# A change to a kernel

A Trainium2 kernel in raw Bass. Each change is traced through the code before it is run; then its result is given, and at the end why.

## The inputs

The reference program's inputs, by name, type and shape:

~~~text
x: float32 [16, 112, 256]
ctx_1024: float32 [16, 375, 256]
L0_xattn_Wq: float32 [256, 256]
L0_xattn_bq: float32 [256]
L0_xattn_Wk: float32 [256, 256]
L0_xattn_bk: float32 [256]
L0_xattn_Wv: float32 [256, 256]
L0_xattn_bv: float32 [256]
L0_xattn_Wo: float32 [256, 256]
L0_xattn_bo: float32 [256]
L0_ffn_classifier_weight: float32 [40, 256]
L0_ffn_e_score_correction_bias: float32 [40]
L0_ffn_gate_up_proj: float32 [40, 256, 256]
L0_ffn_down_proj: float32 [32, 256, 128]
L1_xattn_Wq: float32 [256, 256]
L1_xattn_bq: float32 [256]
L1_xattn_Wk: float32 [256, 256]
L1_xattn_bk: float32 [256]
L1_xattn_Wv: float32 [256, 256]
L1_xattn_bv: float32 [256]
L1_xattn_Wp: float32 [256, 256]
L1_xattn_bp: float32 [256]
L1_ffn_w_gate: float32 [704, 256]
L1_ffn_w_up: float32 [704, 256]
L1_ffn_w_down: float32 [256, 704]
~~~

## The kernel

This version passes the check below. Parts that the changes do not touch are left out, as marked.

~~~python
import numpy as np
import concourse.bass as bass
from concourse import mybir
from contextlib import ExitStack
F32 = mybir.dt.float32
F16 = mybir.dt.float16
U32 = mybir.dt.uint32
ALU = mybir.AluOpType
ACT = mybir.ActivationFunctionType
AX_X = mybir.AxisListType.X
B, S, D = 16, 112, 256
M = 375
KC = 125
NJ = M // KC
H, HD = 16, 16
C2 = D // 128
PAIRS = H // 2
GT, GI = 4, 4
ER, EZ, TOPK, EI = 32, 8, 6, 128
ET = ER + EZ
ESCALE = 2.5
CH = 4
CB = B // CH
CT = CB * S
FI = 704
FCH = [128] * 5 + [64]
EPS = 1e-5
PRED = 1.0 - 2.0 ** -22
MAGIC = 1.5 * 2.0 ** 22
class Chain:
    def __init__(self, eng, sem):
        self.eng, self.sem, self.base, self.i, self.per, self.k = eng, sem, 0, None, 0, 0
    def enter(self, i, per):
        self.i, self.per, self.k = i, per, 0
    def leave(self, trips):
        assert self.k == self.per, f"{self.k} links in a pass, not {self.per}"
        self.base += trips * self.per
        self.i, self.k = None, 0
    def link(self, ins):
        ins.then_inc(self.sem, 1)
        self.k += 1
        if self.i is None:
            self.base += 1
            self.k = 0
            self.eng.wait_ge(self.sem, self.base)
        else:
            self.eng.wait_ge(self.sem, self.i * self.per + (self.base + self.k))
def build(nc, x, ctxT, attn, wc, ebias, wgu, wdn, fg, fu, fd, out):
    ctx = ExitStack()
    with ctx:
        def sb(name, shape, dt=F32):
            return ctx.enter_context(nc.sbuf_tensor(name, shape, dt))
        def sem(name):
            return ctx.enter_context(nc.semaphore(name))
        kscr = nc.dram_tensor("kscr", (B, 2, D, M), F16, kind="Internal").ap()
        qscr = nc.dram_tensor("qscr", (B, 2, D, S), F16, kind="Internal").ap()
        X = sb("X", [S, B * D])
# ... lines 58 to 79 left out
        Vx = [sb(f"Vx{p}", [128, NJ, H, 32]) for p in (0, 1)]
        Pr = [sb(f"Pr{p}", [128, NJ, H, S]) for p in (0, 1)]
        ext = sb("ext", [128, H])
        mm16 = sb("mm16", [128, 2 * H], F16)
# ... lines 84 to 87 left out
        On = sb("On", [128, C2, S])
        xT2 = sb("xT2", [128, C2, B * S])
        wc_sb = sb("wc_sb", [128, C2, ET])
        eb_sb = sb("eb_sb", [128, ET])
        W = sb("W", [128, B * ET])
        rt = sb("rt", [128, 8, ET])
        r8 = sb("r8", [128, 8])
        rs = sb("rs", [128, 4])
        wgu_sb = [sb(f"wgu{p}", [128, C2, 2 * EI]) for p in (0, 1)]
        wdn_sb = [sb(f"wdn{p}", [128, D]) for p in (0, 1)]
        gs = [sb(f"gs{p}", [128, CT]) for p in (0, 1)]
        hE = [sb(f"hE{p}", [128, CT]) for p in (0, 1)]
        wraw = sb("wraw", [128, 6 * D])
        fgT = sb("fgT", [128, C2, FI])
        fuT = sb("fuT", [128, C2, FI])
        fdT = sb("fdT", [128, 6, D])
        sg = sb("sg", [128, FI])
        hf = sb("hf", [128, FI])
        qh = sb("qh", [128, FI])
        xq = sb("xq", [128, D])
        xqT = sb("xqT", [128, C2, S])
        hT = sb("hT", [128, 6, S])
        rc6 = sb("rc6", [128, 96])
        amax = sb("amax", [128, 96])
        sc6 = sb("sc6", [128, 96])
        spare = Pr[0][:, :, :, :].rearrange("r j h q -> r (j h q)")
        qr, qc, wqu = (spare[:, 6 * D * n:6 * D * (n + 1)] for n in range(3))
        ps = ctx.enter_context(nc.psum_tensor("ps", [128, 8, 512], F32))
        s_w = sem("s_w")
        s_id = sem("s_id")
        s_ms = sem("s_ms")
        s_dch = sem("s_dch")
        s_mv = sem("s_mv")
# ... lines 121 to 130 left out
        s_vm, s_ve = sem("s_vm"), sem("s_ve")
        s_st, s_ex = sem("s_st"), sem("s_ex")
        s_av, s_on, s_ym, s_y = sem("s_av"), sem("s_on"), sem("s_ym"), sem("s_y")
        s_oe, s_to, s_oq, s_tn = sem("s_oe"), sem("s_to"), sem("s_oq"), sem("s_tn")
        s_rxn, s_rt, s_rxT, s_lg, s_lx, s_re = (sem(n) for n in ("s_rxn", "s_rt", "s_rxT", "s_lg", "s_lx", "s_re"))
        s_rT2, s_xe = sem("s_rT2"), sem("s_xe")
        s_ew = [sem(f"s_ew{p}") for p in (0, 1)]
        s_gu, s_si, s_he, s_yd, s_ya = (sem(n) for n in ("s_gu", "s_si", "s_he", "s_yd", "s_ya"))
        s_fw = sem("s_fw")
        s_fq, s_ft, s_fe = sem("s_fq"), sem("s_ft"), sem("s_fe")
        s_zm = sem("s_zm")
        s_zx, s_zt, s_zT = sem("s_zx"), sem("s_zt"), sem("s_zT")
        s_zg, s_zs, s_zh, s_zht, s_zhT, s_zd, s_zy = (sem(n) for n in (
            "s_zg", "s_zs", "s_zh", "s_zht", "s_zhT", "s_zd", "s_zy"))
        s_out = sem("s_out")
        block = ctx.enter_context(nc.Block())
        NW = 16 * (2 * 7 + 1 + 2)
        def kslot(s):
            return (0, 0, 1)[s]
        def qslot(s):
            return (0, 1, 0)[s]
        @block.sync
        def _(sp):
            for par in (0, 1):
                sp.sem_inc(s_kst[par], 16)
            sp.dma_start(X[:, :].rearrange("q (b d) -> q b d", b=B), x.rearrange("b q d -> q b d")).then_inc(s_w, 16)
            for l in (0, 1):
                a = attn[l]
                for dst, src in ((wq[l], a["wq"]), (wk[l], a["wk"]), (wv[l], a["wv"]), (wo[l], a["wo"])):
                    sp.dma_start(dst[:, :, :], src.rearrange("(c p) o -> p c o", p=128)).then_inc(s_w, 16)
                sp.dma_start(bqk[l][:, :], a["bqk"]).then_inc(s_w, 16)
                sp.dma_start(bv_sb[l][:, :], a["bv"]).then_inc(s_w, 16)
                sp.dma_start(bo_sb[l][:, :], a["bo"]).then_inc(s_w, 16)
            sp.dma_start(wc_sb[:, :, :], wc.rearrange("(c p) o -> p c o", p=128)).then_inc(s_w, 16)
            sp.dma_start(eb_sb[:, :], ebias.partition_broadcast(128)).then_inc(s_w, 16)
            for l in (0, 1):
                def load_ctx(b, par):
                    sp.dma_start(ctx_sb[par][:, :, :],
                                 ctxT[bass.ds(b, 1)].rearrange("b (c p) m -> p (b c) m", p=128)).then_inc(s_ctx[par], 16)
                def store_split(b, n, par):
                    for s_part in (s_kh, s_kl, s_qh, s_ql):
                        sp.wait_ge(s_part, n)
                    sp.dma_start(kscr[bass.ds(b, 1)].rearrange("b s (c p) m -> p (b s c) m", p=128),
                                 ksp[par][:, :, :, :].rearrange("p s c m -> p (s c) m")).then_inc(s_kst[par], 16)
                    sp.dma_start(qscr[bass.ds(b, 1)].rearrange("b s (c p) m -> p (b s c) m", p=128),
                                 qsp[par][:, :, :, :].rearrange("p s c m -> p (s c) m")).then_inc(s_kst[par], 16)
                if l == 1:
                    sp.wait_ge(s_moe, 1)
                for par in (0, 1):
                    load_ctx(par, par)
                with sp.Fori(0, B // 2 - 1) as i:
                    for par in (0, 1):
                        n = i * 2 + (B * l + par + 2)
# ... lines 184 to 190 left out
                def load_kq(b, par):
                    sp.dma_start(ctx_sb[par][:, :, :],
                                 ctxT[bass.ds(b, 1)].rearrange("b (c p) m -> p (b c) m", p=128)).then_inc(s_vc[par], 16)
                    for s in range(3):
                        kd = kscr[bass.ds(b, 1), kslot(s)].rearrange("b (p r) m -> r (b p) m", r=32)
                        sp.dma_start(Kp[par][32 * s:32 * s + 32, :, :], kd).then_inc(s_kq[par], 16)
                        for a in (0, 1):
                            qd = qscr[bass.ds(b, 1), qslot(s)].rearrange("b (p a r) m -> a r (b p) m", a=2, r=HD)[a]
                            r0 = 32 * s + HD * a
                            sp.dma_start(Qz[par][r0:r0 + HD, :, a, :], qd).then_inc(s_kq[par], 16)
                sp.wait_ge(s_mv, 7)
                def flatten(g, par):
                    sp.wait_ge(s_mT, g + 1)
                    for part in (0, 1):
                        sp.dma_start(Qz[par][96 + part:97 + part, :, :, :].rearrange("o p a q -> o (p a) q"),
                                     mT[H * part:H * part + H, :]).then_inc(s_fl, 16)
                load_kq(0, 0)
                load_kq(1, 1)
                flatten(B * l, 0)
                with sp.Fori(0, B // 2 - 1) as i:
                    for par in (0, 1):
                        flatten(i * 2 + (B * l + par + 1), 1 - par)
                        sp.wait_ge(s_av, i * 2 + (B * l + par + 3))
                        load_kq(i * 2 + (par + 2), par)
                flatten(B * l + B - 1, 1)
                if l == 0:
                    with sp.Fori(0, ER // 2) as i:
                        for par in (0, 1):
                            sp.wait_ge(s_yd, i * (2 * CH) + (CH * (par + 1)))
                            e = i * 2 + par
                            sp.dma_start(wgu_sb[par][:, :, :], wgu[bass.ds(e, 1)].rearrange(
                                "e (c p) o -> p (e c) o", p=128)).then_inc(s_ew[par], 16)
                            sp.dma_start(wdn_sb[par][:, :], wdn[bass.ds(e, 1)].rearrange(
                                "e p o -> p (e o)")).then_inc(s_ew[par], 16)
            for n, w in enumerate((fg, fu)):
                if n >= 1:
                    sp.wait_ge(s_fq, n)
                sp.dma_start(wraw[:, 0:5 * D].rearrange("p (t d) -> p t d", d=D),
                             w[0:640, :].rearrange("(t p) d -> p t d", p=128)).then_inc(s_fw, 16)
                sp.dma_start(wraw[0:64, 5 * D:6 * D], w[640:704, :]).then_inc(s_fw, 16)
            sp.wait_ge(s_fq, 2)
            sp.dma_start(wraw[:, 0:2 * FI].rearrange("p (t d) -> p t d", d=FI),
                         fd.rearrange("(t p) d -> p t d", p=128)).then_inc(s_fw, 16)
            with sp.Fori(0, B) as i:
                sp.wait_ge(s_zy, i + 1)
                sp.dma_start(out[bass.ds(i, 1)].rearrange("b q d -> q (b d)"), X[:, bass.ds(i * D, D)]).then_inc(s_out, 16)
            sp.wait_ge(s_out, 16 * B)
        @block.gpsimd
        def _(pool):
            nc.gpsimd.memset(ones[:, :], 1.0).then_inc(s_ms, 1)
            nc.gpsimd.memset(ident[:, :], 0.0).then_inc(s_id, 1)
            nc.gpsimd.memset(ident16[:, :], 0.0).then_inc(s_id, 1)
            pool.wait_ge(s_id, 2)
            for m in (ident, ident16):
                nc.gpsimd.affine_select(out=m[:, :], in_=m[:, :], compare_op=ALU.not_equal, fill=1.0, base=0,
                                        pattern=[[-1, 128]], channel_multiplier=1).then_inc(s_id, 1)
        @block.tensor
        def _(pe):
            mm = nc.tensor.matmul
            pe.wait_ge(s_w, NW)
            pe.wait_ge(s_id, 4)
            pe.wait_ge(s_ms, 1)
            pe.wait_ge(s_mv, 7)
            pe.sem_inc(s_km, 1)
            for start in (s_tx, s_kh, s_kl, s_qh, s_ql, s_oq, s_y, s_rT2):
                pe.sem_inc(start, 1)
            pe.sem_inc(s_av, 2)
            pe.sem_inc(s_mx, 2)
            pe.sem_inc(s_ex, 2)
            for l in (0, 1):
                g0 = B * l
                if l == 1:
                    pe.wait_ge(s_moe, 1)
                with pe.Fori(0, B // 2) as i:
                    for par in (0, 1):
                        n = i * 2 + (g0 + par + 1)
# ... lines 267 to 288 left out
                def score_rows(g, par, h):
                    pe.wait_ge(s_mx, g * H + (h + 1))
                    last = mm(ps[0:S, h % 2, 0:M], Qz[par][0:96, h // 2, h % 2, :], Kp[par][0:96, h // 2, :],
                              start=True, stop=True)
                    last.then_inc(s_sq, 1)
                def score_cols(g, par, t, j):
                    k = NJ * t + j
                    pe.wait_ge(s_ex, g * (NJ * GT) + (k + 1))
                    for u in (0, 1):
                        p = 2 * t + u
                        last = mm(ps[0:KC, 2 + k % 2, u * 2 * S:(u + 1) * 2 * S], Kp[par][0:98, p, j * KC:(j + 1) * KC],
                                  Qz[par][0:98, p, :, :].rearrange("r a q -> r (a q)"), start=True, stop=True)
                    last.then_inc(s_st, 1)
                def sum_values(g, par, t):
                    pe.wait_ge(s_ex, g * (NJ * GT) + (NJ * (t + 1) + 2))
                    if t == 0:
                        pe.wait_ge(s_ve, g * 2 + 2)
                        pe.wait_ge(s_oq, g + 1)
                    for j in range(NJ):
                        for q in range(GI):
                            h = GI * t + q
                            last = mm(ps[32 * q:32 * q + 32, 4, t * S:(t + 1) * S], Vx[par][0:KC, j, h, :],
                                      Pr[par][0:KC, j, h, :], start=(j == 0), stop=(j == NJ - 1))
                    if t == GT - 1:
                        last.then_inc(s_av, 1)
                def turn_sums(g):
                    pe.wait_ge(s_oe, g + 1)
                    for t in range(GT):
                        last = nc.tensor.transpose(ps[0:S, 4, 128 * t:128 * t + 128], Ot[:, t, :], ident[:, :])
                    last.then_inc(s_to, 1)
                def turn_values(g):
                    pe.wait_ge(s_oq, g + 2)
                    pe.wait_ge(s_y, g + 1)
                    for c in range(C2):
                        last = nc.tensor.transpose(ps[:, 7, D + S * c:D + S * (c + 1)], Oq[0:S, 128 * c:128 * c + 128],
                                                   ident[0:S, 0:S])
                    last.then_inc(s_tn, 1)
                def turn_maxima(g):
                    pe.wait_ge(s_mm, g + 1)
                    nc.tensor.transpose(ps[0:2 * H, 6, 256:256 + S // 2].bitcast(F16), mm16[0:S, :],
                                        ident16[0:S, 0:S]).then_inc(s_mt, 1)
                def project_values(g, par, n2):
                    pe.wait_ge(s_vc[par], n2)
                    pe.wait_ge(s_mT, g + 1)
                    for j in range(NJ):
                        for c in range(C2):
                            last = mm(ps[0:KC, 5 + j // 2, (j % 2) * D:(j % 2 + 1) * D],
                                      ctx_sb[par][:, c, j * KC:(j + 1) * KC], wv[l][:, c, :],
                                      start=(c == 0), stop=(c == C2 - 1))
                    last.then_inc(s_vm, 1)
                def project_out(g):
                    pe.wait_ge(s_on, g + 1)
                    mm(ps[0:S, 7, 0:D], ones[0:1, 0:S], bo_sb[l][0:1, :], start=True, stop=False)
                    for c in range(C2):
                        last = mm(ps[0:S, 7, 0:D], On[:, c, :], wo[l][:, c, :], start=False, stop=(c == C2 - 1))
                    last.then_inc(s_ym, 1)
# ... lines 345 to 373 left out
                with pe.Fori(0, B // 2 - 1) as i:
                    batch(i * 2 + (g0 + 1), 1, True, True, i * 16 + 16 * (half + 2))
                    batch(i * 2 + (g0 + 2), 0, True, True, i * 16 + 16 * (half + 2))
                batch(g0 + B - 1, 1, True, False, None)
                turn_values(g0 + B - 1)
                project_out(g0 + B - 1)
                if l == 0:
                    with pe.Fori(0, B // 2) as i:
                        for par in (0, 1):
                            n = i * 2 + (par + 1)
# ... lines 384 to 388 left out
                            last.then_inc(s_rt, 1)
                            pe.wait_ge(s_rxT, n)
                            for c in range(C2):
                                last = mm(ps[0:S, 2 + par, 0:ET], xT[par][:, c, :], wc_sb[:, c, :],
                                          start=(c == 0), stop=(c == C2 - 1))
                            last.then_inc(s_lg, 1)
                    pe.wait_ge(s_re, B)
                    pe.wait_ge(s_rT2, B + 1)
                    pe.sem_inc(s_yd, 2 * CH)
                    pe.sem_inc(s_he, 2)
                    def up(n, par, c):
                        k = c % 2
                        for half_, bank in ((0, 0), (1, 2)):
                            for q in range(C2):
                                last = mm(ps[:, bank + k, 0:CT], wgu_sb[par][:, q, EI * half_:EI * half_ + EI],
                                          xT2[:, q, c * CT:(c + 1) * CT], start=(q == 0), stop=(q == C2 - 1))
                        last.then_inc(s_gu, 1)
                    def down(n, par, c):
                        k = c % 2
                        pe.wait_ge(s_he, n + 3)
                        pe.wait_ge(s_ya, n + 1)
                        for v in range(CB):
                            last = mm(ps[0:S, 4 + 2 * k + v // 2, (v % 2) * D:(v % 2 + 1) * D],
                                      hE[k][:, v * S:(v + 1) * S], wdn_sb[par][:, :], start=True, stop=True)
                        last.then_inc(s_yd, 1)
                    with pe.Fori(0, ER // 2) as i:
                        for par in (0, 1):
                            pe.wait_ge(s_ew[par], i * 32 + 32)
                            for c in range(CH):
                                n = i * (2 * CH) + (par * CH + c)
                                pe.wait_ge(s_he, n + 1)
                                up(n, par, c)
                                if c >= 1:
                                    down(i * (2 * CH) + (par * CH + c - 1), par, c - 1)
                            down(i * (2 * CH) + (par * CH + CH - 1), par, CH - 1)
            k = 0
            for w, dst in ((0, fgT), (1, fuT), (2, fdT)):
                pe.wait_ge(s_fq, w + 1)
                for a in range(6 if w < 2 else 2):
                    for c in range(C2 if w < 2 else 6):
                        if k >= 2:
# ... lines 430 to 451 left out
            def ffn_down(i):
                pe.wait_ge(s_zh, i + 1)
                for c in range(6):
                    last = nc.tensor.transpose(ps[0:FCH[c], 5 + c // 3, (c % 3) * S:(c % 3 + 1) * S],
                                               qh[0:S, 128 * c:128 * c + FCH[c]], ident[0:S, 0:S])
                last.then_inc(s_zht, 1)
                pe.wait_ge(s_zhT, i * 3 + 3)
                for c in range(6):
                    last = mm(ps[0:S, 7, 0:D], hT[0:FCH[c], c, :], fdT[0:FCH[c], c, :], start=(c == 0), stop=(c == 5))
                last.then_inc(s_zd, 1)
# ... lines 462 to 467 left out
        def _(act):
            A = nc.scalar.activation
            for l in (0, 1):
                g0 = B * l
                if l == 0:
                    act.wait_ge(s_w, NW)
                else:
                    act.wait_ge(s_moe, 1)
                with act.Fori(0, B // 2) as i:
                    for par in (0, 1):
                        n = i * 2 + (g0 + par + 1)
                        act.wait_ge(s_tx, n + 1)
                        A(xT[par][:, :, :].rearrange("p c q -> p (c q)"), ps[:, 6 + par, 0:C2 * S], ACT.Copy).then_inc(s_xT, 1)
                        act.wait_ge(s_km, n + 1)
                        act.wait_ge(s_kst[par], i * 32 + (32 * (B // 2 * l) + 16))
                        for m in range(C2):
                            last = A(ksp[par][:, 0, m, :], ps[:, 2 * par + m, 0:M], ACT.Identity, bias=bqk[l][:, 2 + m:3 + m])
                        last.then_inc(s_kh, 1)
                        act.wait_ge(s_qm, n)
                        for m in range(C2):
                            last = A(qsp[par][:, 0, m, :], ps[:, 4 + par, m * S:(m + 1) * S], ACT.Identity,
# ... lines 489 to 491 left out
                def exps(g, par, t):
                    for j in range(NJ):
                        k = NJ * t + j
                        act.wait_ge(s_st, g * (NJ * GT) + (k + 1))
                        A(Pr[par][0:KC, j, GI * t:GI * t + GI, :].rearrange("r h q -> r (h q)"),
                          ps[0:KC, 2 + k % 2, 0:GI * S], ACT.Exp, scale=scale).then_inc(s_ex, 1)
                def values_out(g, par):
                    act.wait_ge(s_vm, g + 1)
                    A(Vx[par][0:KC, 0:2, :, 0:HD],
                      ps[0:KC, 5, :].rearrange("r (j h d) -> r j h d", j=2, d=HD), ACT.Copy).then_inc(s_ve, 1)
                    A(Vx[par][0:KC, 2, :, 0:HD], ps[0:KC, 6, 0:D].rearrange("r (h d) -> r h d", d=HD),
                      ACT.Copy).then_inc(s_ve, 1)
                def values_turned(g):
                    act.wait_ge(s_tn, g + 1)
                    for c in range(C2):
                        last = A(On[:, c, :], ps[:, 7, D + S * c:D + S * (c + 1)], ACT.Identity, bias=bv_sb[l][:, c:c + 1])
                    last.then_inc(s_on, 1)
                def batch(g, par, prev, more):
                    act.wait_ge(s_av, g + 1)
                    for t in range(GT):
                        exps(g, par, t)
                        if prev and t == 0:
                            values_turned(g - 1)
                    act.wait_ge(s_av, g + 3)
                    A(Ot[:, :, :].rearrange("r t q -> r (t q)"), ps[:, 4, 0:GT * S], ACT.Copy).then_inc(s_oe, 1)
                    if more:
                        values_out(g + 1, 1 - par)
                values_out(g0, 0)
                batch(g0, 0, False, True)
                with act.Fori(0, B // 2 - 1) as i:
                    batch(i * 2 + (g0 + 1), 1, True, True)
                    batch(i * 2 + (g0 + 2), 0, True, True)
                batch(g0 + B - 1, 1, True, False)
                values_turned(g0 + B - 1)
                if l == 0:
                    with act.Fori(0, B // 2) as i:
                        for par in (0, 1):
                            n = i * 2 + (par + 1)
                            act.wait_ge(s_rt, n)
                            A(xT[par][:, :, :].rearrange("p c q -> p (c q)"), ps[:, par, 0:C2 * S], ACT.Copy).then_inc(s_rxT, 1)
                            for c in range(C2):
                                last = A(xT2[:, c, bass.ds((i * 2 + par) * S, S)], ps[:, par, c * S:(c + 1) * S], ACT.Copy)
                            last.then_inc(s_rT2, 1)
                            act.wait_ge(s_lx, n)
                            A(rt[0:S, 1, :], rt[0:S, 0, :], ACT.Exp).then_inc(s_xe, 1)
                    with act.Fori(0, ER // 2) as i:
                        for c2 in range(2 * CH):
                            n = i * (2 * CH) + c2
                            k = c2 % 2
                            act.wait_ge(s_gu, n + 1)
                            act.wait_ge(s_he, n + 1)
                            A(gs[k][:, :], ps[:, k, 0:CT], ACT.Silu).then_inc(s_si, 1)
            k = 0
            for w, dst in ((0, fgT), (1, fuT), (2, fdT)):
                for a in range(6 if w < 2 else 2):
                    for c in range(C2 if w < 2 else 6):
                        act.wait_ge(s_ft, k + 1)
                        if w < 2:
                            o, r, n = dst[:, c, 128 * a:128 * a + FCH[a]], 128, FCH[a]
# ... lines 551 to 554 left out
            def gate(i):
                act.wait_ge(s_zt, i + 1)
                A(xqT[:, :, :].rearrange("p c q -> p (c q)"), ps[:, 4, 0:C2 * S], ACT.Copy).then_inc(s_zT, 1)
                act.wait_ge(s_zg, i + 1)
                A(sg[0:S, :].rearrange("p (a b) -> p a b", a=2), ps[0:S, 0:2, 0:FI // 2], ACT.Silu).then_inc(s_zs, 1)
            def turned(i):
                act.wait_ge(s_zht, i + 1)
                A(hT[:, 0:3, :].rearrange("p c q -> p (c q)"), ps[:, 5, 0:3 * S], ACT.Copy).then_inc(s_zhT, 1)
                A(hT[:, 3:5, :].rearrange("p c q -> p (c q)"), ps[:, 6, 0:2 * S], ACT.Copy).then_inc(s_zhT, 1)
                A(hT[0:64, 5, :], ps[0:64, 6, 2 * S:3 * S], ACT.Copy).then_inc(s_zhT, 1)
# ... lines 565 to 570 left out
        def _(dve):
            V = nc.vector
            ch = Chain(dve, s_dch)
            def hold():
                V.memset(junk[:, :], 0.0)
# ... lines 576 to 593 left out
            def layer_norm(b, dst):
                return V.tensor_scalar(dst[0:S, :], X[:, bass.ds(b * D, D)], mv[0:S, bass.ds(b * 2, 1)],
                                       rstd[0:S, bass.ds(b, 1)], ALU.subtract, ALU.mult)
# ... lines 597 to 616 left out
            dve.wait_ge(s_mv, 7)
            dve.wait_ge(s_w, NW)
            for l in (0, 1):
                g0 = B * l
                norms()
                def split_low(n, par):
                    dve.wait_ge(s_kh, n + 1)
                    for m in range(C2):
                        last = V.scalar_tensor_tensor(ksp[par][:, 1, m, :], ps[:, 2 * par + m, 0:M],
                                                      bqk[l][:, 2 + m:3 + m], ksp[par][:, 0, m, :], ALU.add, ALU.subtract)
                    last.then_inc(s_kl, 1)
                    dve.wait_ge(s_qh, n + 1)
                    for m in range(C2):
                        last = V.scalar_tensor_tensor(qsp[par][:, 1, m, :], ps[:, 4 + par, m * S:(m + 1) * S],
                                                      bqk[l][:, m:m + 1], qsp[par][:, 0, m, :], ALU.add, ALU.subtract)
                    last.then_inc(s_ql, 1)
# ... lines 633 to 644 left out
                def maxima(g, h0, h1):
                    for h in range(h0, h1):
                        dve.wait_ge(s_sq, g * H + (h + 1))
                        V.tensor_reduce(ext[0:S, h:h + 1], ps[0:S, h % 2, 0:M], AX_X, red).then_inc(s_mx, 1)
                def maxima_out(g):
                    dve.wait_ge(s_mx, g * H + (H + 2))
                    ch.link(V.tensor_scalar(mm16[0:S, 0:H], ext[0:S, :], -1.0, None, ALU.mult))
                    V.scalar_tensor_tensor(mm16[0:S, H:2 * H], ext[0:S, :], -1.0, mm16[0:S, 0:H],
                                           ALU.mult, ALU.subtract).then_inc(s_mm, 1)
                    dve.wait_ge(s_mt, g + 1)
                    if not (isinstance(g, int) and g == 0):
                        dve.wait_ge(s_fl, g * 32)
                    V.tensor_copy(mT[0:2 * H, :], ps[0:2 * H, 6, 256:256 + S // 2].bitcast(F16)).then_inc(s_mT, 1)
                def normalise(g):
                    dve.wait_ge(s_to, g + 1)
                    sums = ps[0:S, 4, :].rearrange("q (h e) -> q h e", e=32)
                    ch.link(V.reciprocal(den[0:S, :], sums[:, :, HD]))
                    V.tensor_tensor(Oq[0:S, :].rearrange("q (h d) -> q h d", d=HD), sums[:, :, 0:HD],
                                    den[0:S, :].rearrange("q (h o) -> q h o", o=1).broadcast_to([S, H, HD]),
                                    ALU.mult).then_inc(s_oq, 1)
                def residual(g, b):
                    dve.wait_ge(s_ym, g + 1)
                    xb = X[:, bass.ds(b * D, D)]
                    V.tensor_tensor(xb, xb, ps[0:S, 7, 0:D], ALU.add).then_inc(s_y, 1)
                def batch(g, b, prev, more):
                    if prev:
                        normalise(g - 1)
                    if more:
                        maxima(g + 1, 0, 10)
                    if prev:
                        residual(g - 1, b - 1)
                    if more:
                        maxima(g + 1, 10, H)
                        maxima_out(g + 1)
# ... lines 679 to 690 left out
                if l == 0:
                    norms()
                    with dve.Fori(0, B // 2) as i:
                        ch.enter(i, 2 * 20)
                        for par in (0, 1):
# ... lines 696 to 699 left out
                            ch.link(V.tensor_reduce(rs[0:S, 0:1], ps[0:S, 2 + par, 0:ET], AX_X, ALU.max))
                            V.tensor_scalar(lg, ps[0:S, 2 + par, 0:ET], rs[0:S, 0:1], None, ALU.subtract).then_inc(s_lx, 1)
                            dve.wait_ge(s_xe, n)
                            ch.link(V.tensor_reduce(rs[0:S, 1:2], p_, AX_X, ALU.add))
# ... lines 704 to 709 left out
                            ch.link(V.tensor_scalar(gt, bi, least, None, ALU.is_gt))
                            ch.link(V.tensor_reduce(rs[0:S, 2:3], gt, AX_X, ALU.add))
                            ch.link(V.tensor_scalar(eq, bi, least, None, ALU.is_equal))
                            src, step = eq, 1
                            while step < ET:
                                dst = (cu, c2)[(step.bit_length() - 1) % 2]
                                V.tensor_copy(dst[:, 0:step], src[:, 0:step])
                                ch.link(V.tensor_tensor(dst[:, step:ET], src[:, step:ET], src[:, 0:ET - step], ALU.add))
                                src, step = dst, 2 * step
                            ch.link(V.tensor_scalar(cu, src, rs[0:S, 2:3], float(TOPK), ALU.add, ALU.is_le))
                            ch.link(V.tensor_tensor(eq, eq, cu, ALU.mult))
                            ch.link(V.tensor_tensor(mk, gt, eq, ALU.add))
                            wb = W[0:S, bass.ds((i * 2 + par) * ET, ET)]
                            ch.link(V.scalar_tensor_tensor(wb, p_, ESCALE, mk, ALU.mult, ALU.mult))
                            ch.link(V.tensor_reduce(rs[0:S, 2:3], W[0:S, bass.ds((i * 2 + par) * ET + ER, EZ)], AX_X, ALU.add))
                            xb = X[:, bass.ds((i * 2 + par) * D, D)]
                            V.scalar_tensor_tensor(xb, xn[par][0:S, :], rs[0:S, 2:3], xb, ALU.mult, ALU.add).then_inc(s_re, 1)
                            dve.wait_ge(s_re, n)
                    ch.leave(B // 2)
                    def add_experts(n, e, c):
                        k = c % 2
                        dve.wait_ge(s_yd, n + (1 + 2 * CH))
                        for v in range(CB):
                            b = CB * c + v
                            xb = X[:, b * D:(b + 1) * D]
                            last = V.scalar_tensor_tensor(xb, ps[0:S, 4 + 2 * k + v // 2, (v % 2) * D:(v % 2 + 1) * D],
                                                          W[0:S, bass.ds(e + b * ET, 1)], xb, ALU.mult, ALU.add)
                        last.then_inc(s_ya, 1)
                    dve.sem_inc(s_ya, 2)
                    with dve.Fori(0, ER // 2) as i:
                        for par in (0, 1):
                            for c in range(CH):
                                n = i * (2 * CH) + (par * CH + c)
                                k = c % 2
                                dve.wait_ge(s_si, n + 1)
                                dve.wait_ge(s_yd, n + (2 * CH - 1))
                                V.tensor_tensor(hE[k][:, :], gs[k][:, :], ps[:, 2 + k, 0:CT], ALU.mult).then_inc(s_he, 1)
                                if c >= 1:
                                    add_experts(i * (2 * CH) + (par * CH + c - 1), i * 2 + par, c - 1)
                            add_experts(i * (2 * CH) + (par * CH + CH - 1), i * 2 + par, CH - 1)
                    dve.wait_ge(s_ya, ER * CH + 2)
                    V.memset(rs[:, 3:4], 0.0).then_inc(s_moe, 1)
            for w in range(3):
                dve.wait_ge(s_fw, (32, 64, 80)[w])
                if w >= 1:
                    dve.wait_ge(s_ft, (0, 12, 24)[w])
                quantise(128, wraw, wqu, (96, 96, 88)[w]).then_inc(s_fq, 1)
            dve.wait_ge(s_fe, 36)
            def quantise_x(i):
                ch.link(layer_norm(i, xn[0]))
                if not (isinstance(i, int) and i == 0):
                    dve.wait_ge(s_zt, i)
                quantise(S, xn[0], xq, D // 16).then_inc(s_zx, 1)
            def ffn(i, more):
                dve.wait_ge(s_zs, i + 1)
                hm = V.tensor_tensor(hf[0:S, :].rearrange("p (a b) -> p a b", a=2),
                                     sg[0:S, :].rearrange("p (a b) -> p a b", a=2), ps[0:S, 2:4, 0:FI // 2], ALU.mult)
                hm.then_inc(s_zm, 1)
                dve.wait_ge(s_zm, i + 1)
                quantise(S, hf, qh, FI // 16).then_inc(s_zh, 1)
                if more:
                    quantise_x(i + 2)
                dve.wait_ge(s_zd, i + 1)
                xb = X[:, bass.ds(i * D, D)]
                V.tensor_tensor(xb, xb, ps[0:S, 7, 0:D], ALU.add).then_inc(s_zy, 1)
            norms()
            quantise_x(0)
# ... lines 777 to 783 left out
def kernel(**inputs):
# ... lines 785 to 788 left out
    def give(name, a):
        a = np.ascontiguousarray(a)
        arrays[name] = a
        return nc.dram_tensor(name, a.shape, mybir.dt.from_np(a.dtype), kind="ExternalInput").ap()
    g = {k: np.asarray(v) for k, v in inputs.items()}
    attn = []
    for l, wo in ((0, "o"), (1, "p")):
        p = f"L{l}_xattn_"
        bias = np.stack([g[p + "bq"][:128], g[p + "bq"][128:], g[p + "bk"][:128], g[p + "bk"][128:]], axis=1)
        attn.append({"wq": give(f"wq_{l}", g[p + "Wq"].T), "wk": give(f"wk_{l}", g[p + "Wk"].T),
                     "wv": give(f"wv_{l}", g[p + "Wv"].T), "wo": give(f"wo_{l}", g[p + "W" + wo].T),
                     "bqk": give(f"bqk_{l}", bias), "bv": give(f"bv_{l}", g[p + "bv"].reshape(C2, 128).T),
                     "bo": give(f"bo_{l}", g[p + "b" + wo].reshape(1, D))})
    args = [give("x_in", g["x"]), give("ctxT", g["ctx_1024"].transpose(0, 2, 1)), attn,
            give("wc", g["L0_ffn_classifier_weight"].T), give("ebias", g["L0_ffn_e_score_correction_bias"]),
            give("wgu", g["L0_ffn_gate_up_proj"][:ER].transpose(0, 2, 1)),
            give("wdn", g["L0_ffn_down_proj"].transpose(0, 2, 1)),
            give("fg", g["L1_ffn_w_gate"]), give("fu", g["L1_ffn_w_up"]), give("fd", g["L1_ffn_w_down"])]
    out = nc.dram_tensor("out", (B, S, D), F32, kind="ExternalOutput").ap()
    build(nc, *args, out)
    r = run_bass_kernel_spmd(nc, [arrays], core_ids=[0])
    return r.results[0]["out"]
~~~

## The check

Each version is built for the chip and then run in the instruction-level simulator with its race detector on. The run must end, and the outputs must be finite and agree with the reference within bounds. A version can fail by a data race, a semaphore race, a deadlock, NaN or inf, wrong values, a read of memory that it has not written, or a refusal by the build. The simulator fills memory that was never written with NaN and refuses most reads of bytes that still belong to an earlier tile. The race detector takes semaphore waits and drains, with what follows from them, as order. Queue order serves between TensorE's matmuls and transposes, except in the row-tile case below; on another engine it does not order a compute instruction's write after an earlier compute instruction's read, whatever the distance. It also counts as data races, when nothing orders them, two engines on one PSUM bank and 32-partition quadrant, reads included; two matmuls from different row tiles of one tiling mode into one bank and quadrant; and two Pool instructions in which different Q7 cores both read or both write the same 16 partitions, the cores being counted from each operand's start partition. A wait on an engine's compute instruction covers its earlier compute instructions. Most reads of SBUF or PSUM bytes last written under another tensor's name are refused, padding included.

## Change 1, to the kernel above

~~~diff
--- before.py
+++ after.py
@@ -45,7 +45,15 @@
             self.eng.wait_ge(self.sem, self.base)
         else:
             self.eng.wait_ge(self.sem, self.i * self.per + (self.base + self.k))
-def build(nc, x, ctxT, attn, wc, ebias, wgu, wdn, fg, fu, fd, out):
+class Tally:
+    def __init__(self, eng, name):
+        self.eng, self.reg = eng, eng.alloc_register(name)
+        eng.reg_mov(self.reg, 0)
+    def now(self):
+        return self.eng.snap(self.reg, min_val=0, max_val=ER * CH)
+    def step(self, n=1):
+        self.eng.reg_add(self.reg, self.reg, n)
+def build(nc, x, ctxT, attn, wc, ebias, powers, wgu, wdn, fg, fu, fd, out):
     ctx = ExitStack()
     with ctx:
         def sb(name, shape, dt=F32):
@@ -95,8 +103,12 @@
         rs = sb("rs", [128, 4])
         wgu_sb = [sb(f"wgu{p}", [128, C2, 2 * EI]) for p in (0, 1)]
         wdn_sb = [sb(f"wdn{p}", [128, D]) for p in (0, 1)]
-        gs = [sb(f"gs{p}", [128, CT]) for p in (0, 1)]
-        hE = [sb(f"hE{p}", [128, CT]) for p in (0, 1)]
+        pow_sb = sb("pow_sb", [1, ER // 2])
+        onecol = sb("onecol", [128, 1])
+        used = sb("used", [128, CH * ER])
+        used1 = sb("used1", [1, CH * ER])
+        words = sb("words", [1, 2 * CH])
+        masks = sb("masks", [1, 2 * CH], U32)
         wraw = sb("wraw", [128, 6 * D])
         fgT = sb("fgT", [128, C2, FI])
         fuT = sb("fuT", [128, C2, FI])
@@ -111,6 +123,8 @@
         amax = sb("amax", [128, 96])
         sc6 = sb("sc6", [128, 96])
         spare = Pr[0][:, :, :, :].rearrange("r j h q -> r (j h q)")
+        hE = [[Pr[p][:, :, :, :].rearrange("r j h q -> r (j h q)")[:, c * CT:(c + 1) * CT] for c in range(CH)]
+              for p in (0, 1)]
         qr, qc, wqu = (spare[:, 6 * D * n:6 * D * (n + 1)] for n in range(3))
         ps = ctx.enter_context(nc.psum_tensor("ps", [128, 8, 512], F32))
         s_w = sem("s_w")
@@ -134,7 +148,9 @@
         s_oe, s_to, s_oq, s_tn = sem("s_oe"), sem("s_to"), sem("s_oq"), sem("s_tn")
         s_rxn, s_rt, s_rxT, s_lg, s_lx, s_re = (sem(n) for n in ("s_rxn", "s_rt", "s_rxT", "s_lg", "s_lx", "s_re"))
         s_rT2, s_xe = sem("s_rT2"), sem("s_xe")
-        s_ew = [sem(f"s_ew{p}") for p in (0, 1)]
+        s_gw = [sem(f"s_gw{p}") for p in (0, 1)]
+        s_dw = [sem(f"s_dw{p}") for p in (0, 1)]
+        s_us, s_uc, s_mk = sem("s_us"), sem("s_uc"), sem("s_mk")
         s_gu, s_si, s_he, s_yd, s_ya = (sem(n) for n in ("s_gu", "s_si", "s_he", "s_yd", "s_ya"))
         s_fw = sem("s_fw")
         s_fq, s_ft, s_fe = sem("s_fq"), sem("s_ft"), sem("s_fe")
@@ -144,11 +160,15 @@
             "s_zg", "s_zs", "s_zh", "s_zht", "s_zhT", "s_zd", "s_zy"))
         s_out = sem("s_out")
         block = ctx.enter_context(nc.Block())
-        NW = 16 * (2 * 7 + 1 + 2)
+        NW = 16 * (2 * 7 + 1 + 3)
         def kslot(s):
             return (0, 0, 1)[s]
         def qslot(s):
             return (0, 1, 0)[s]
+        def load_masks(eng):
+            eng.wait_ge(s_mk, 1)
+            return [[eng.value_load(masks[0:1, 2 * c + p:2 * c + p + 1], min_val=0, max_val=2 ** (ER // 2) - 1)
+                     for p in (0, 1)] for c in range(CH)]
         @block.sync
         def _(sp):
             for par in (0, 1):
@@ -163,6 +183,7 @@
                 sp.dma_start(bo_sb[l][:, :], a["bo"]).then_inc(s_w, 16)
             sp.dma_start(wc_sb[:, :, :], wc.rearrange("(c p) o -> p c o", p=128)).then_inc(s_w, 16)
             sp.dma_start(eb_sb[:, :], ebias.partition_broadcast(128)).then_inc(s_w, 16)
+            sp.dma_start(pow_sb[:, :], powers).then_inc(s_w, 16)
             for l in (0, 1):
                 def load_ctx(b, par):
                     sp.dma_start(ctx_sb[par][:, :, :],
@@ -214,14 +235,26 @@
                         load_kq(i * 2 + (par + 2), par)
                 flatten(B * l + B - 1, 1)
                 if l == 0:
-                    with sp.Fori(0, ER // 2) as i:
+                    def load_gate_up(e, par):
+                        sp.dma_start(wgu_sb[par][:, :, :], wgu[bass.ds(e, 1)].rearrange(
+                            "e (c p) o -> p (e c) o", p=128)).then_inc(s_gw[par], 16)
+                    def load_down(e, par):
+                        sp.dma_start(wdn_sb[par][:, :], wdn[bass.ds(e, 1)].rearrange(
+                            "e p o -> p (e o)")).then_inc(s_dw[par], 16)
+                    for par in (0, 1):
+                        load_gate_up(par, par)
+                        load_down(par, par)
+                    bits = load_masks(sp)
+                    passed = Tally(sp, "sp_passed")
+                    with sp.Fori(0, ER // 2 - 1) as i:
                         for par in (0, 1):
-                            sp.wait_ge(s_yd, i * (2 * CH) + (CH * (par + 1)))
-                            e = i * 2 + par
-                            sp.dma_start(wgu_sb[par][:, :, :], wgu[bass.ds(e, 1)].rearrange(
-                                "e (c p) o -> p (e c) o", p=128)).then_inc(s_ew[par], 16)
-                            sp.dma_start(wdn_sb[par][:, :], wdn[bass.ds(e, 1)].rearrange(
-                                "e p o -> p (e o)")).then_inc(s_ew[par], 16)
+                            e = i * 2 + (par + 2)
+                            passed.step(sum((bits[c][par] >> i & 1 for c in range(1, CH)), bits[0][par] >> i & 1))
+                            n = passed.now()
+                            sp.wait_ge(s_he, n + 2)
+                            load_gate_up(e, par)
+                            sp.wait_ge(s_ya, n + 2)
+                            load_down(e, par)
             for n, w in enumerate((fg, fu)):
                 if n >= 1:
                     sp.wait_ge(s_fq, n)
@@ -238,6 +271,7 @@
         @block.gpsimd
         def _(pool):
             nc.gpsimd.memset(ones[:, :], 1.0).then_inc(s_ms, 1)
+            nc.gpsimd.memset(onecol[:, :], 1.0).then_inc(s_ms, 1)
             nc.gpsimd.memset(ident[:, :], 0.0).then_inc(s_id, 1)
             nc.gpsimd.memset(ident16[:, :], 0.0).then_inc(s_id, 1)
             pool.wait_ge(s_id, 2)
@@ -249,7 +283,7 @@
             mm = nc.tensor.matmul
             pe.wait_ge(s_w, NW)
             pe.wait_ge(s_id, 4)
-            pe.wait_ge(s_ms, 1)
+            pe.wait_ge(s_ms, 2)
             pe.wait_ge(s_mv, 7)
             pe.sem_inc(s_km, 1)
             for start in (s_tx, s_kh, s_kl, s_qh, s_ql, s_oq, s_y, s_rT2):
@@ -392,35 +426,47 @@
                                 last = mm(ps[0:S, 2 + par, 0:ET], xT[par][:, c, :], wc_sb[:, c, :],
                                           start=(c == 0), stop=(c == C2 - 1))
                             last.then_inc(s_lg, 1)
-                    pe.wait_ge(s_re, B)
+                    pe.wait_ge(s_us, 1)
                     pe.wait_ge(s_rT2, B + 1)
-                    pe.sem_inc(s_yd, 2 * CH)
-                    pe.sem_inc(s_he, 2)
-                    def up(n, par, c):
-                        k = c % 2
-                        for half_, bank in ((0, 0), (1, 2)):
-                            for q in range(C2):
-                                last = mm(ps[:, bank + k, 0:CT], wgu_sb[par][:, q, EI * half_:EI * half_ + EI],
-                                          xT2[:, q, c * CT:(c + 1) * CT], start=(q == 0), stop=(q == C2 - 1))
-                        last.then_inc(s_gu, 1)
-                    def down(n, par, c):
-                        k = c % 2
-                        pe.wait_ge(s_he, n + 3)
-                        pe.wait_ge(s_ya, n + 1)
-                        for v in range(CB):
-                            last = mm(ps[0:S, 4 + 2 * k + v // 2, (v % 2) * D:(v % 2 + 1) * D],
-                                      hE[k][:, v * S:(v + 1) * S], wdn_sb[par][:, :], start=True, stop=True)
-                        last.then_inc(s_yd, 1)
-                    with pe.Fori(0, ER // 2) as i:
-                        for par in (0, 1):
-                            pe.wait_ge(s_ew[par], i * 32 + 32)
-                            for c in range(CH):
-                                n = i * (2 * CH) + (par * CH + c)
+                    mm(ps[0:1, 4, 0:CH * ER], onecol[0:S, :], used[0:S, :], start=True, stop=True).then_inc(s_uc, 1)
+                    for start in (s_he, s_ya):
+                        pe.sem_inc(start, 2)
+                    bits = load_masks(pe)
+                    ups_done, downs_done = Tally(pe, "pe_ups"), Tally(pe, "pe_downs")
+                    def ups(i, par, n16):
+                        pe.wait_ge(s_gw[par], n16)
+                        for c in range(CH):
+                            with pe.If(bits[c][par] >> i & 1):
+                                n = ups_done.now()
                                 pe.wait_ge(s_he, n + 1)
-                                up(n, par, c)
-                                if c >= 1:
-                                    down(i * (2 * CH) + (par * CH + c - 1), par, c - 1)
-                            down(i * (2 * CH) + (par * CH + CH - 1), par, CH - 1)
+                                for half_, bank in ((0, 0), (1, 2)):
+                                    for q in range(C2):
+                                        last = mm(ps[:, bass.ds((n & 1) + bank, 1), 0:CT],
+                                                  wgu_sb[par][:, q, EI * half_:EI * half_ + EI],
+                                                  xT2[:, q, c * CT:(c + 1) * CT], start=(q == 0), stop=(q == C2 - 1))
+                                last.then_inc(s_gu, 1)
+                                ups_done.step()
+                    def downs(i, par, n16):
+                        pe.wait_ge(s_dw[par], n16)
+                        for c in range(CH):
+                            with pe.If(bits[c][par] >> i & 1):
+                                n = downs_done.now()
+                                pe.wait_ge(s_he, n + 3)
+                                pe.wait_ge(s_ya, n + 1)
+                                for v in range(CB):
+                                    last = mm(ps[0:S, bass.ds((n & 1) * 2 + (4 + v // 2), 1), (v % 2) * D:(v % 2 + 1) * D],
+                                              hE[par][c][:, v * S:(v + 1) * S], wdn_sb[par][:, :], start=True, stop=True)
+                                last.then_inc(s_yd, 1)
+                                downs_done.step()
+                    ups(0, 0, 16)
+                    with pe.Fori(0, ER // 2 - 1) as i:
+                        ups(i, 1, i * 16 + 16)
+                        downs(i, 0, i * 16 + 16)
+                        ups(i + 1, 0, i * 16 + 32)
+                        downs(i, 1, i * 16 + 16)
+                    ups(ER // 2 - 1, 1, 8 * ER)
+                    downs(ER // 2 - 1, 0, 8 * ER)
+                    downs(ER // 2 - 1, 1, 8 * ER)
             k = 0
             for w, dst in ((0, fgT), (1, fuT), (2, fdT)):
                 pe.wait_ge(s_fq, w + 1)
@@ -534,13 +580,17 @@
                             last.then_inc(s_rT2, 1)
                             act.wait_ge(s_lx, n)
                             A(rt[0:S, 1, :], rt[0:S, 0, :], ACT.Exp).then_inc(s_xe, 1)
+                    bits = load_masks(act)
+                    silus_done = Tally(act, "act_silus")
                     with act.Fori(0, ER // 2) as i:
-                        for c2 in range(2 * CH):
-                            n = i * (2 * CH) + c2
-                            k = c2 % 2
-                            act.wait_ge(s_gu, n + 1)
-                            act.wait_ge(s_he, n + 1)
-                            A(gs[k][:, :], ps[:, k, 0:CT], ACT.Silu).then_inc(s_si, 1)
+                        for par in (0, 1):
+                            for c in range(CH):
+                                with act.If(bits[c][par] >> i & 1):
+                                    n = silus_done.now()
+                                    act.wait_ge(s_gu, n + 1)
+                                    A(hE[par][c], ps[:, bass.ds(n & 1, 1), 0:CT].rearrange("p o q -> p (o q)"),
+                                      ACT.Silu).then_inc(s_si, 1)
+                                    silus_done.step()
             k = 0
             for w, dst in ((0, fgT), (1, fuT), (2, fdT)):
                 for a in range(6 if w < 2 else 2):
@@ -726,28 +776,57 @@
                             V.scalar_tensor_tensor(xb, xn[par][0:S, :], rs[0:S, 2:3], xb, ALU.mult, ALU.add).then_inc(s_re, 1)
                             dve.wait_ge(s_re, n)
                     ch.leave(B // 2)
-                    def add_experts(n, e, c):
-                        k = c % 2
-                        dve.wait_ge(s_yd, n + (1 + 2 * CH))
-                        for v in range(CB):
-                            b = CB * c + v
-                            xb = X[:, b * D:(b + 1) * D]
-                            last = V.scalar_tensor_tensor(xb, ps[0:S, 4 + 2 * k + v // 2, (v % 2) * D:(v % 2 + 1) * D],
-                                                          W[0:S, bass.ds(e + b * ET, 1)], xb, ALU.mult, ALU.add)
-                        last.then_inc(s_ya, 1)
-                    dve.sem_inc(s_ya, 2)
-                    with dve.Fori(0, ER // 2) as i:
-                        for par in (0, 1):
-                            for c in range(CH):
-                                n = i * (2 * CH) + (par * CH + c)
-                                k = c % 2
+                    dve.wait_ge(s_re, B)
+                    for c in range(CH):
+                        wc_ = W[0:S, c * CB * ET:(c + 1) * CB * ET].rearrange("q (v e) -> q v e", v=CB)[:, :, 0:ER]
+                        last = V.tensor_reduce(
+                            used[0:S, c * ER:(c + 1) * ER].rearrange("q (p i) -> q p i", p=2),
+                            wc_.rearrange("q v (i p) -> q p i v", p=2), AX_X, ALU.max)
+                    ch.link(last)
+                    V.tensor_scalar(used[0:S, :], used[0:S, :], 0.0, None, ALU.is_gt).then_inc(s_us, 1)
+                    dve.wait_ge(s_uc, 1)
+                    ch.link(V.tensor_scalar(used1[:, :], ps[0:1, 4, 0:CH * ER], 0.0, None, ALU.is_gt))
+                    u3 = used1[:, :].rearrange("o (k i) -> o k i", i=ER // 2)
+                    ch.link(V.tensor_tensor(u3, u3, pow_sb[:, :].rearrange("o (k i) -> o k i", k=1).broadcast_to(
+                        [1, 2 * CH, ER // 2]), ALU.mult))
+                    ch.link(V.tensor_reduce(words[:, :], u3, AX_X, ALU.add))
+                    V.tensor_copy(masks[:, :], words[:, :]).then_inc(s_mk, 1)
+                    bits = load_masks(dve)
+                    gated, added = Tally(dve, "dve_gated"), Tally(dve, "dve_added")
+                    def gate_experts(i, par):
+                        for c in range(CH):
+                            with dve.If(bits[c][par] >> i & 1):
+                                n = gated.now()
                                 dve.wait_ge(s_si, n + 1)
-                                dve.wait_ge(s_yd, n + (2 * CH - 1))
-                                V.tensor_tensor(hE[k][:, :], gs[k][:, :], ps[:, 2 + k, 0:CT], ALU.mult).then_inc(s_he, 1)
-                                if c >= 1:
-                                    add_experts(i * (2 * CH) + (par * CH + c - 1), i * 2 + par, c - 1)
-                            add_experts(i * (2 * CH) + (par * CH + CH - 1), i * 2 + par, CH - 1)
-                    dve.wait_ge(s_ya, ER * CH + 2)
+                                V.tensor_tensor(hE[par][c], hE[par][c],
+                                                ps[:, bass.ds((n & 1) + 2, 1), 0:CT].rearrange("p o q -> p (o q)"),
+                                                ALU.mult).then_inc(s_he, 1)
+                                gated.step()
+                    def add_experts(i, par):
+                        for c in range(CH):
+                            with dve.If(bits[c][par] >> i & 1):
+                                n = added.now()
+                                dve.wait_ge(s_yd, n + 1)
+                                dve.wait_ge(s_ya, n + 2)
+                                for v in range(CB):
+                                    b = CB * c + v
+                                    xb = X[:, b * D:(b + 1) * D]
+                                    y = ps[0:S, bass.ds((n & 1) * 2 + (4 + v // 2), 1), (v % 2) * D:(v % 2 + 1) * D]
+                                    last = V.scalar_tensor_tensor(xb, y.rearrange("q o d -> q (o d)"),
+                                                                  W[0:S, bass.ds(i * 2 + (b * ET + par), 1)], xb,
+                                                                  ALU.mult, ALU.add)
+                                last.then_inc(s_ya, 1)
+                                added.step()
+                    gate_experts(0, 0)
+                    with dve.Fori(0, ER // 2 - 1) as i:
+                        gate_experts(i, 1)
+                        add_experts(i, 0)
+                        gate_experts(i + 1, 0)
+                        add_experts(i, 1)
+                    gate_experts(ER // 2 - 1, 1)
+                    add_experts(ER // 2 - 1, 0)
+                    add_experts(ER // 2 - 1, 1)
+                    dve.wait_ge(s_ya, added.now() + 2)
                     V.memset(rs[:, 3:4], 0.0).then_inc(s_moe, 1)
             for w in range(3):
                 dve.wait_ge(s_fw, (32, 64, 80)[w])
@@ -801,6 +880,7 @@
                      "bo": give(f"bo_{l}", g[p + "b" + wo].reshape(1, D))})
     args = [give("x_in", g["x"]), give("ctxT", g["ctx_1024"].transpose(0, 2, 1)), attn,
             give("wc", g["L0_ffn_classifier_weight"].T), give("ebias", g["L0_ffn_e_score_correction_bias"]),
+            give("powers", 2.0 ** np.arange(ER // 2, dtype=np.float32).reshape(1, -1)),
             give("wgu", g["L0_ffn_gate_up_proj"][:ER].transpose(0, 2, 1)),
             give("wdn", g["L0_ffn_down_proj"].transpose(0, 2, 1)),
             give("fg", g["L1_ffn_w_gate"]), give("fu", g["L1_ffn_w_up"]), give("fd", g["L1_ffn_w_down"])]
~~~

### Trace

1. Hunks in diff order.
- `Tally`: a per-engine register counter. `build` gains `powers`.
- Buffers: `gs` and the old `hE` go; `pow_sb`, `onecol`, `used`, `used1`, `words`, `masks` come. `hE[p][c]` becomes a 448-column view of `Pr[p]`.
- Semaphores: `s_ew` becomes `s_gw` and `s_dw`; `s_us`, `s_uc`, `s_mk` are new. `NW` becomes 16*18. `load_masks` is new.
- SP: first weight loads, then a counted loop of 15 trips.
- Pool: memset of `onecol`, so `s_ms` reaches 2.
- PE: count matmul into bank 4, then conditional `ups` and `downs`.
- ACT: conditional Silu into `hE`.
- DVE: mask building, then conditional gate and add.
- Host: the `powers` array.

2. Start-up counts. `s_w` takes X (1), 2*7 and `wc`, `ebias`, `powers`: 18 DMAs, so NW = 288 agrees. DVE waits NW before reading `pow_sb`. PE waits `s_ms` at 2, so `onecol` is written first. SBUF use shrinks: 7168 bytes per partition leave and about 1.2 KB come.

3. Mask layout. `used` column c*32 + p*16 + i is the maximum over four batches of W at e = 2i + p. `u3` has k = 2c + p, and `masks[2c+p]` is read into `bits[c][p]`. Bit i comes from power 2^i, and the sum is at most 65535, exact in fp32. `bits >> i & 1` parses as `(bits >> i) & 1`. The DVE chain is linked: reductions, `ch.link(last)`, compare with `s_us`; then `s_uc`, three links, and the copy with `s_mk`. All four readers wait `s_mk`. The indexing agrees.

4. Bank 4. Does the count matmul meet an older reader? PE waits `s_us`, which lies after DVE's attention reads; ACT's `Ot` copy was ordered by `s_oe`. DVE reads `ps[0:1, 4, ...]` before `s_mk`, and PE waits `s_mk` before any `downs`. Bank 4 is ordered. Banks 0 to 3 from the router are covered by `s_rT2` at B+1 and by `s_us`, since DVE waits `s_re` at B first.

5. PSUM rotation in the experts. `s_he` and `s_ya` start at 2, by PE before its matmuls. Tile n of `ups` waits `s_he >= n+1`, so tiles up to n-2 are gated; gating follows Silu through `s_si`. Tile 0 waits 1, tile 2 waits 3, tile 127 waits 128. Banks n&1 and 2+(n&1) are free of both readers. `downs` waits `s_he >= n+3`, so tile n is gated, and `s_ya >= n+1`, so tile n-2 is added; banks are 4,5 or 6,7. Every engine visits tiles in expert order, so the separate tallies agree.

6. Is `hE[par][c]` overwritten while PE still reads it? ACT waits only `s_gu >= n+1`. For expert 2i+2 that increment comes from `ups(i + 1, 0, ...)`, issued after `downs(i, 0, ...)`. The Trainium skill's TensorE page says matmuls start and complete in program order, so the increment implies the older reads are over. Odd experts: `ups(i+1,1)` follows `downs(i,1)`. Layer 1 writes `Pr` again after `s_moe`, which follows all adds.

7. Deadlock. PE runs ups 0, ups 1, downs 0, ups 2, downs 1; DVE runs gate 0, gate 1, add 0, gate 2, add 1. The orders match. SP loads gate-up for expert 2 after gate 0, and down for expert 2 after add 0, neither of which needs those loads. At the end both finish with downs 30, 31 and adds 30, 31. `8 * ER` = 256 = 16 loads. No cycle.

8. Operands. `V.scalar_tensor_tensor` in the adds and the gate multiply each take one PSUM input. Silu writes all 128 rows of `hE`, so PE reads only written bytes. PE outputs keep a size-1 dimension; element counts agree. Register pressure from the many `now()` calls cannot be settled here, and the Trainium skill does not say.

9. SP reuse of weight buffers, expert with tiles. For e = 2, par 0, n is the number of tiles of expert 0, say 4. `sp.wait_ge(s_he, n + 2)` means those gates finished, hence the ups that read `wgu_sb[0]`, hence PE's wait on `s_gw[0]` at 16. `s_ya >= n+2` likewise covers `downs` and `s_dw[0]`. A middle trip, i = 7, is the same with n the running total.

10. The same loop, expert with no tile in any chunk. Can SP pass without the earlier load having landed? `passed.step` adds 0. Take expert 0: n = 0, and both waits are `>= 2`, met by `pe.sem_inc(start, 2)`. Nothing then ties SP to PE's `s_gw[0] >= 16`, yet `load_gate_up(2, 0)` writes `wgu_sb[0]`, already the target of expert 0's DMA. Neither PE's sem_inc nor `s_mk` follows that DMA.

11. A later empty expert, say 5, loading 7. SP has passed `s_ya` for expert 4, so `downs(2,0)` finished; before it PE ran `ups(2,1)`, which waits `s_gw[1]` unconditionally. So the gate-up load of 5 is covered if expert 4 has tiles, which softens step 10. The down load is not: `pe.wait_ge(s_dw[par], n16)` for 5 sits in `downs(2,1)`, after `downs(2,0)`. SP's `s_ya` value is already met, so `load_down(7, 1)` writes `wdn_sb[1]` with the load of 5 unordered. The DMA page says two DMAs through the same engine are not ordered; only the completion semaphore is. Both also increment `s_dw[1]`, so PE's wait could be met by mixed increments.

12. Does an empty expert occur? The data are not printed. With even routing, 1792 tokens taking 6 of 40 leave none empty. But the masks serve only if whole tiles of 448 tokens go unused, which needs a strong skew from `ebias` or the classifier, and such a skew readily empties an expert in all four chunks. In the old loop each load waited on a fixed `s_yd` count that every expert advanced.

13. Weighing. The pipeline itself closes; the riskiest access there is Silu into `hE`, closed by `s_gu` after `downs`. The open fault is the weight reload behind an empty expert: two unordered DMA writes to `wdn_sb[par]`, with a semaphore mix on `s_dw` behind it. It depends on the routing. The forecast leans towards a data race on those loads, with a pass if every expert among 0 to 29 receives a token.

Verdict before the run: it fails with a data race (chance of passing: 46 in 100).

### Result

The version passed the check.

## Why change 1 passed

A near version failed with a data race:

~~~text
PsumBankConflict: PSUM bank conflict (core 0): Activation READ(ps) and the earlier PE WRITE(ps) both use PSUM bank 0, partitions 0-31, and nothing orders them: the earlier instruction is PE instruction #1894 and engine Activation is only synchronized with PE instructions through #1893.
Prior Instruction I-1609 :  PE Matmult out=[dt.float32@ps_set+448:[[4096, 1], [1, 1]]] in=[dt.float32@onecol_set:[[1, 128], [1, 1]], dt.float32@onecol_set:[[1, 128], [1, 1]]] start_tensor_calc=True stop_tensor_calc=True tile_size=(128, 32) tile_position=(0, 0)  update:S[s_ue]++1
[cut]
~~~

From that version to this one (the hunks that bear on the fault; 3 others are left out):

~~~diff
--- before.py
+++ after.py
@@ -52,6 +52,6 @@
     def now(self):
         return self.eng.snap(self.reg, min_val=0, max_val=ER * CH)
-    def step(self):
-        self.eng.reg_add(self.reg, self.reg, 1)
+    def step(self, n=1):
+        self.eng.reg_add(self.reg, self.reg, n)
 def build(nc, x, ctxT, attn, wc, ebias, powers, wgu, wdn, fg, fu, fd, out):
     ctx = ExitStack()
@@ -233,13 +236,24 @@
                 flatten(B * l + B - 1, 1)
                 if l == 0:
-                    with sp.Fori(0, ER // 2) as i:
+                    def load_gate_up(e, par):
+                        sp.dma_start(wgu_sb[par][:, :, :], wgu[bass.ds(e, 1)].rearrange(
+                            "e (c p) o -> p (e c) o", p=128)).then_inc(s_gw[par], 16)
+                    def load_down(e, par):
+                        sp.dma_start(wdn_sb[par][:, :], wdn[bass.ds(e, 1)].rearrange(
+                            "e p o -> p (e o)")).then_inc(s_dw[par], 16)
+                    for par in (0, 1):
+                        load_gate_up(par, par)
+                        load_down(par, par)
+                    bits = load_masks(sp)
+                    passed = Tally(sp, "sp_passed")
+                    with sp.Fori(0, ER // 2 - 1) as i:
                         for par in (0, 1):
-                            e = i * 2 + par
-                            sp.wait_ge(s_ue, i * 2 + (par + 1))
-                            sp.dma_start(wgu_sb[par][:, :, :], wgu[bass.ds(e, 1)].rearrange(
-                                "e (c p) o -> p (e c) o", p=128)).then_inc(s_gw[par], 16)
-                            sp.wait_ge(s_de, i * 2 + (par + 1))
-                            sp.dma_start(wdn_sb[par][:, :], wdn[bass.ds(e, 1)].rearrange(
-                                "e p o -> p (e o)")).then_inc(s_dw[par], 16)
+                            e = i * 2 + (par + 2)
+                            passed.step(sum((bits[c][par] >> i & 1 for c in range(1, CH)), bits[0][par] >> i & 1))
+                            n = passed.now()
+                            sp.wait_ge(s_he, n + 2)
+                            load_gate_up(e, par)
+                            sp.wait_ge(s_ya, n + 2)
+                            load_down(e, par)
             for n, w in enumerate((fg, fu)):
                 if n >= 1:
@@ -420,5 +430,5 @@
                     pe.wait_ge(s_rT2, B + 1)
                     mm(ps[0:1, 4, 0:CH * ER], onecol[0:S, :], used[0:S, :], start=True, stop=True).then_inc(s_uc, 1)
-                    for start in (s_ue, s_de, s_he, s_ya):
+                    for start in (s_he, s_ya):
                         pe.sem_inc(start, 2)
                     bits = load_masks(pe)
@@ -437,5 +447,4 @@
                                 last.then_inc(s_gu, 1)
                                 ups_done.step()
-                        mm(ps[0:1, 0, CT:CT + 1], onecol[:, :], onecol[:, :], start=True, stop=True).then_inc(s_ue, 1)
                     def downs(i, par, n16):
                         pe.wait_ge(s_dw[par], n16)
@@ -450,5 +459,4 @@
                                 last.then_inc(s_yd, 1)
                                 downs_done.step()
-                        mm(ps[0:1, 0, CT:CT + 1], onecol[:, :], onecol[:, :], start=True, stop=True).then_inc(s_de, 1)
                     ups(0, 0, 16)
                     with pe.Fori(0, ER // 2 - 1) as i:
~~~

The riskiest place is how SP learns that a weight buffer is free.

The near version used marker matmuls. After the chunks of `ups`, PE ran `mm(ps[0:1, 0, CT:CT + 1], onecol[:, :], onecol[:, :], start=True, stop=True).then_inc(s_ue, 1)`, with a twin on `s_de` in `downs`. The message names the pair: the `s_ue` marker, PE instruction #1894, writes bank 0, partitions 0-31. An ACT read of bank 0, likely the Silu, is synchronised only through #1893, likely the matmul that carries `s_gu`. No wait held the marker back until ACT had finished. Column 448 lies outside the Silu's 0 to 447, which does not help. The deciding rule, in the PSUM skill page and in the message, is that two engines on one bank and quadrant need an order.

This version has no markers. SP sums the mask bits and waits `sp.wait_ge(s_he, n + 2)`, then `sp.wait_ge(s_ya, n + 2)`. With starts of 2, n gates and n adds are over, so the matmuls that fed them have read `wgu_sb` and `wdn_sb`. Every matmul left on bank 0 in the expert loop waits `s_he >= n+1`, which means tile n-2 is gated and so its Silu is done.

On a chip. No chip run of this version is shown, and a pass in the simulator leaves that open.

The trace in hindsight. Step 12 went wrong. It says that a skew strong enough to leave tiles unused "readily empties an expert in all four chunks". That was assumed: no routing data is printed, and the same step found that even routing empties none. A tile is one expert in one chunk, so the masks can save work while every expert keeps a tile elsewhere. Step 13 then let this guess carry the forecast.

The pass shows that the race was not reported on these inputs, likely because no expert among 0 to 29 was empty. Steps 10 and 11 still read the code correctly: for an empty expert `passed.step` adds 0, and SP's two waits leave at least that expert's earlier down load unordered. The passing version keeps that weakness for other inputs (not run).

Steps 5 and 9 gave the reasons for the pass, from `sp.wait_ge(s_he, n + 2)`, `sp.wait_ge(s_ya, n + 2)` and `pe.wait_ge(s_he, n + 1)`. The counts in steps 2, 5 and 7 hold on recount.

To carry over. Where a completion marker is replaced by a counted wait, check that the count covers every reader of the buffer, and treat a zero-count case as an input condition to be established, not presumed. A marker matmul needs its own order against every engine that uses its PSUM bank and quadrant.
